# A change to a kernel

A Trainium2 kernel in Tile for eight cores. Each change is traced through the code before it is run; then its result is given, and at the end why.

## The inputs

From the reference program:

~~~python
kernel_name = 'mk_adj_resnorm_d2_adj_r2_e39ee8'
~~~

The reference program's inputs, by name, type and shape, before any split over the cores:

~~~text
x: bfloat16 [4096, 128]
adj: bfloat16 [4096, 4096]
L0_gnn_d_list: bfloat16 [3, 4096]
L0_gnn_weight: bfloat16 [128, 128]
L0_gnn_filt: bfloat16 [3, 4096]
L0_gnn_bias: bfloat16 [128]
L1_gnn_W_in: bfloat16 [128, 128]
L1_gnn_W_out: bfloat16 [128, 128]
~~~

## The kernel

This version passes the check below.

~~~python
from contextlib import ExitStack
import concourse.bass as bass
from concourse import mybir
from concourse.replica_groups import get_cc_xor_peer_info
from concourse.masks import make_identity
F32 = mybir.dt.float32
BF = mybir.dt.bfloat16
ACTF = mybir.ActivationFunctionType
ALU = mybir.AluOpType
AX = mybir.AxisListType
ET = mybir.EngineType
GROUPS = [list(range(8))]
EPS = 1e-5
def input_shard_spec():
    return {}
def kernel(tc, ins, outs):
    nc = tc.nc
    x, adj = ins["x"], ins["adj"]
    w0, wi, wo = ins["L0_gnn_weight"], ins["L1_gnn_W_in"], ins["L1_gnn_W_out"]
    dl, fl, bias = ins["L0_gnn_d_list"], ins["L0_gnn_filt"], ins["L0_gnn_bias"]
    out = outs[0]
    adj_own = adj.rearrange("(q c b a e) j -> c q b a e j", q=4, c=8, b=2, a=32, e=2)
    x_own = x.rearrange("(q c b a e) f -> c q a b (e f)", q=4, c=8, b=2, a=32, e=2)
    x_all = x.rearrange("(q w a e) f -> q a w (e f)", q=4, w=16, a=32, e=2)
    dl_own = dl.rearrange("r (q c s) -> c (r q) s", q=4, c=8)
    fl_own = fl.rearrange("r (q c s) -> c (r q) s", q=4, c=8)
    out_v = out.rearrange("(q c b a e) f -> b q a c (e f)", q=4, c=8, b=2, a=32, e=2)
    with (
        tc.sbuf_pool(name="sb", bufs=1) as sb,
        tc.sbuf_pool(name="tmp", bufs=3) as tmp,
        tc.psum_pool(name="ps", bufs=1) as ps,
    ):
        def bank(n, shape=(128, 512), dt=F32):
            return ps.tile(list(shape), dt, name=f"bank{n}", tag=f"bank{n}")
        L = [
            [(j0, sb.tile([128, 4, n], BF, name=f"L{k}_{j0}")) for j0, n in cols]
            for k, cols in enumerate([((0, 512), (512, 512))] * 4)
        ]
        fill = sb.tile([128, 512], BF, name="fill")
        AT = sb.tile([128, 16, 16, 32], F32, name="AT")
        AN = [[sb.tile([128, 2, 2048], BF, name=f"AN{h}_{b}") for b in range(2)] for h in range(2)]
        AU = [sb.tile([128, 16, 2, 64, 2], BF, name=f"AU{u}") for u in range(2)]
        X = sb.tile([128, 16, 258], BF, name="X")
        XO = sb.tile([128, 4, 128], BF, name="XO")
        Tm = [sb.tile([128, 128], BF, name=f"Tm{k}") for k in range(4)]
        Tall = [sb.tile([128, 8, 128], BF, name=f"Tall{k}") for k in range(4)]
        X1b = [sb.tile([128, 130], BF, name=f"X1b{k}") for k in range(4)]
        X1T = [sb.tile([128, 2, 128], BF, name=f"X1T{h}") for h in range(2)]
        Ym = [sb.tile([128, 2, 128], BF, name=f"Ym{h}") for h in range(2)]
        Yall = [sb.tile([128, 8, 2, 128], BF, name=f"Yall{h}") for h in range(2)]
        Qp = [sb.tile([128, 8, 128], BF, name=f"Qp{q}") for q in range(4)]
        Qall = [sb.tile([128, 8, 128], BF, name=f"Qall{q}") for q in range(4)]
        QT = sb.tile([128, 4, 4, 32], BF, name="QT")
        W0 = sb.tile([128, 128], BF, name="W0")
        WI = sb.tile([128, 128], BF, name="WI")
        WO = sb.tile([128, 130], BF, name="WO")
        wo_in = sb.tile([128, 128], BF, name="wo_in")
        shift = sb.tile([128, 128], BF, name="shift")
        BI = sb.tile([1, 128], BF, name="BI")
        last_row = sb.tile([128, 1], F32, name="last_row")
        ones1 = sb.tile([1, 128], BF, name="ones1")
        ones12 = sb.tile([12, 1], F32, name="ones12")
        ident = sb.tile([128, 128], BF, name="ident")
        D = sb.tile([12, 128], BF, name="D")
        FL = sb.tile([12, 128], BF, name="FL")
        V = sb.tile([12, 128], F32, name="V")
        V2 = sb.tile([12, 2, 2, 4, 32], F32, name="V2")
        M4 = sb.tile([12, 4], F32, name="M4")
        S = sb.tile([128, 4], F32, name="S")
        G = [sb.tile([128, 256], BF, name=f"G{h}") for h in range(2)]
        RD = [sb.tile([128, 128 if k < 2 else 320], BF, name=f"RD{k}") for k in range(4)]
        kd = sb.tile([128, 4, 128], BF, name="kd")
        eps = sb.tile([128, 1], F32, name="eps")
        dmy = sb.tile([128, 1], F32, name="dmy")
        dg = sb.tile([128, 4, 2], F32, name="dg")
        rowdeg = sb.tile([128, 4], F32, name="rowdeg")
        epsd = sb.tile([128, 4], F32, name="epsd")
        rcd = sb.tile([128, 4], F32, name="rcd")
        FA = sb.tile([128, 2, 128], BF, name="FA")
        FB = [sb.tile([128, 128], BF, name=f"FB{u}") for u in range(2)]
        FA_all = sb.tile([128, 8, 2, 128], BF, name="FA_all")
        FB_all = [sb.tile([64, 8, 2, 128], BF, name=f"FB_all{u}") for u in range(2)]
        epsu = sb.tile([128, 2], F32, name="epsu")
        ATb = AT[:].rearrange("p w k c -> p w (k c)").bitcast(BF).rearrange("p w (i e) -> p w e i", e=2)
        def safe_deg(dst, deg):
            n = deg.shape[-1]
            z = tmp.tile([128, n], F32, name=f"z{n}")
            nc.vector.tensor_scalar(out=z[:], in0=deg, scalar1=0.0, scalar2=None, op0=ALU.is_le)
            nc.vector.scalar_tensor_tensor(out=dst, in0=deg, scalar=0.0, in1=z[:], op0=ALU.max, op1=ALU.add)
        def layernorm(srcs, dsts, eps_of, on_act, before_act=None):
            n = len(srcs)
            st = [tmp.tile([128, 6], F32, name=f"st{m}") for m in range(n)]
            mv = [tmp.tile([128, 2], F32, name=f"mv{m}") for m in range(n)]
            sd = [tmp.tile([128, 1], F32, name=f"sd{m}") for m in range(n)]
            rs = [tmp.tile([128, 1], F32, name=f"rs{m}") for m in range(n)]
            nm = tmp.tile([128, 1], F32, name="nm")
            for m in range(n):
                nc.vector.bn_stats(out=st[m][:], in_=srcs[m])
                nc.vector.bn_aggr(out=mv[m][:], in_=st[m][:])
                nc.scalar.activation(out=sd[m][:], in_=mv[m][:, 1:2], func=ACTF.Sqrt, bias=eps_of[m])
            for m in range(n):
                nc.vector.reciprocal(out=rs[m][:], in_=sd[m][:])
                if m in on_act:
                    nc.vector.scalar_tensor_tensor(
                        out=nm[:], in0=mv[m][:, 0:1], scalar=-1.0, in1=rs[m][:], op0=ALU.mult, op1=ALU.mult
                    )
                    if before_act:
                        before_act()
                    nc.scalar.activation(
                        out=dsts[m], in_=srcs[m], func=ACTF.Identity, scale=rs[m][:], bias=nm[:]
                    )
                else:
                    nc.vector.tensor_scalar(
                        out=dsts[m],
                        in0=srcs[m],
                        scalar1=mv[m][:, 0:1],
                        scalar2=rs[m][:],
                        op0=ALU.subtract,
                        op1=ALU.mult,
                    )
        with ExitStack() as stack:
            stack.enter_context(
                tc.manual_schedule(engines={ET.PE, ET.DVE, ET.Activation, ET.SP, ET.Pool})
            )
            nc.vector.memset(X[:, :, 0:1], 1.0)
            nc.vector.memset(X[:, :, 257:258], 1.0)
            nc.vector.memset(eps[:], EPS)
            for q in range(2):
                nc.scalar.dma_start(out=X[32 * q : 32 * q + 32, :, 1:257], in_=x_all[q])
            nc.gpsimd.memset(fill[:], 0.0)
            for t in (FA_all, *FB_all):
                nc.vector.memset(t[:], 0.0)
            cc = stack.enter_context(
                tc.collective(
                    replica_groups=GROUPS,
                    shared_outs=[t[:] for t in (*Tall, *Yall, *Qall, FA_all, *FB_all)],
                    sems=14,
                )
            )
            sems = cc.sems
            n_sent = [0]
            def send(dst, src, **pattern):
                sem = sems[n_sent[0]]
                n_sent[0] += 1
                inc = cc.remote_dma_broadcast_einops(dst[:], src, remote_sem=sem, **pattern)
                cc.wait_inc(sem, inc, acquire=[dst[:]])
            def keep_warm(n, b, cols=512):
                junk = bank(b)
                for _ in range(n):
                    nc.tensor.matmul(junk[:, 0:cols], lhsT=fill[:, 0:128], rhs=fill[:, 0:cols], start=True, stop=True)
            def to_rank0(arm, r):
                chip = arm.logical - arm.logical % 8
                return get_cc_xor_peer_info(chip + r, r, node_id_4=arm.node_id_4)
            def gather(parts):
                mine = sems[n_sent[0] : n_sent[0] + len(parts)]
                n_sent[0] += len(parts)
                for arm in tc.SwitchCoreId([ET.Pool]):
                    me = arm.logical % 8
                    peer = to_rank0(arm, me)
                    for (dst, moves), sem in zip(parts, mine):
                        for to, src in moves(me):
                            cc.remote_dma(
                                to,
                                src,
                                remote_sem=sem,
                                pid=peer.peer_pid,
                                routing_id=peer.peer_routing_id,
                                dma_engine_mask=peer.peer_dma_mask,
                            )
                    if me == 0:
                        inc = sum(to_rank0(arm, r).peer_dma_mask.bit_count() for r in range(8))
                        for (dst, moves), sem in zip(parts, mine):
                            cc.wait_inc(sem, inc * len(moves(0)), acquire=[dst[:]])
            pid_s = nc.sync.partition_id()
            nc.sync.dma_start(out=D[:], in_=dl_own[bass.ds(pid_s, 1)].rearrange("o r s -> (o r) s"))
            nc.sync.dma_start(out=FL[:], in_=fl_own[bass.ds(pid_s, 1)].rearrange("o r s -> (o r) s"))
            def load_cols(k):
                for g, (j0, tile) in enumerate(L[k]):
                    n = tile.shape[-1]
                    for q in range(4):
                        nc.sync.dma_start(
                            out=tile[32 * q : 32 * q + 32, :, :],
                            in_=adj_own[bass.ds(pid_s, 1), :, k // 2, :, k % 2, 1024 * q + j0 : 1024 * q + j0 + n].rearrange(
                                "o q a j -> a (o q) j"
                            ),
                        )
                    if k == 0 and g == 0:
                        for q in (2, 3):
                            nc.sync.dma_start(out=X[32 * q : 32 * q + 32, :, 1:257], in_=x_all[q])
            load_cols(0)
            nc.scalar.activation(out=dmy[:], in_=eps[:], func=ACTF.Sqrt, bias=eps[:])
            for k in (1, 2, 3):
                load_cols(k)
            def load_rows(h, b, q):
                nc.sync.dma_start(
                    out=AN[h][b][32 * q : 32 * q + 32, :, :],
                    in_=adj_own[bass.ds(pid_s, 1), q, b, :, :, 2048 * h : 2048 * h + 2048].rearrange(
                        "o a e j -> (o a) e j"
                    ),
                )
            for q in range(4):
                load_rows(0, 0, q)
            make_identity(nc, ident[:])
            pid_g = nc.gpsimd.partition_id()
            nc.gpsimd.dma_start(out=BI[:], in_=bias[:].unsqueeze(0))
            nc.gpsimd.tensor_copy(
                out=XO[:].rearrange("p (b e) f -> p b (e f)", b=2), in_=X[:, bass.ds(2 * pid_g, 2), 1:257]
            )
            nc.vector.memset(ones1[:], 1.0)
            for k in (2, 3):
                nc.vector.memset(RD[k][:], 0.0)
            nc.vector.memset(ones12[:], 1.0)
            for k in range(4):
                nc.vector.memset(X1b[k][:, 0:1], 1.0)
            nc.vector.tensor_reduce(
                out=M4[:], in_=ident[0:12, 0:12].rearrange("p (r q) -> p q r", r=3), axis=AX.X, op=ALU.add
            )
            keep_warm(12, 4)
            keep_warm(4, 4)
            ups = [None, None]
            n_mm = [0, 0]
            def pass2(k, lo, hi, cores=range(8)):
                h = lo // 256
                if ups[h] is None:
                    ups[h] = bank(2 + 2 * h, (128, 256))
                for c in cores:
                    nc.tensor.matmul(
                        ups[h][:, lo - 256 * h : hi - 256 * h],
                        lhsT=Tall[k][:, c, :],
                        rhs=ATb[:, 2 * c + k // 2, k % 2, lo:hi],
                        start=(n_mm[h] == 0),
                        stop=(k == 3 and c == 7),
                        skip_group_check=True,
                    )
                    n_mm[h] += 1
            def pass1(k, acc, w0, w1):
                for w in range(w0, w1):
                    for e in range(2):
                        nc.tensor.matmul(
                            acc[:, e : e + 129],
                            lhsT=ATb[:, w, e, 128 * k : 128 * k + 128],
                            rhs=X[:, w, 129 * e : 129 * e + 129],
                            skip_group_check=True,
                            start=(w == 0 and e == 0),
                            stop=(w == 15 and e == 1),
                        )
            def col_slice(k, j0):
                at, tile = [t for t in L[k] if t[0] <= j0][-1]
                return tile[:, :, j0 - at : j0 - at + 256]
            def row_scale_inputs():
                nc.vector.tensor_tensor(out=V[:], in0=D[:], in1=D[:], op=ALU.mult)
                nc.vector.tensor_tensor(out=V[:], in0=V[:], in1=FL[:], op=ALU.mult)
                for q in range(4):
                    nc.vector.tensor_scalar(
                        out=V2[:, :, :, q, :],
                        in0=V[:].rearrange("p (b a e) -> p b e a", b=2, e=2),
                        scalar1=M4[:, q : q + 1],
                        scalar2=None,
                        op0=ALU.mult,
                    )
            def row_scale():
                sps = bank(2, (128, 4))
                for k in range(4):
                    nc.tensor.matmul(
                        sps[:, k : k + 1],
                        lhsT=V2[:, k // 2, k % 2].rearrange("p q a -> p (q a)"),
                        rhs=ones12[:],
                        start=True,
                        stop=True,
                    )
                nc.scalar.copy(out=S[:], in_=sps[:])
            acc = None
            zps = [bank(n, (128, 128)) for n in (3, 5, 6, 7)]
            for k in range(4):
                for wq in range(4):
                    nc.vector.transpose(
                        out=AT[:, 4 * wq : 4 * wq + 4, 4 * k : 4 * k + 4, :].rearrange("p w k c -> p k w c"),
                        in_=col_slice(k, 256 * wq)
                        .bitcast(F32)
                        .rearrange("p q (w a) -> p q w a", a=32),
                    )
                    if k == 0 and wq == 1:
                        row_scale_inputs()
                acc = bank(k % 2)
                if k == 0:
                    pass1(k, acc, 0, 8)
                    keep_warm(1, 4)
                    row_scale()
                    for m in range(4):
                        nc.tensor.matmul(zps[m][:], lhsT=ident[:], rhs=XO[:, m, :], start=True, stop=False)
                    pass1(k, acc, 8, 16)
                elif k == 1:
                    pass1(k, acc, 0, 8)
                    keep_warm(1, 4, 256)
                    pass1(k, acc, 8, 16)
                elif k == 2:
                    pass2(0, 0, 256)
                    pass1(k, acc, 0, 8)
                    pass2(0, 256, 384, range(4))
                    pass1(k, acc, 8, 12)
                    pass2(1, 0, 256, range(2))
                    pass1(k, acc, 12, 16)
                else:
                    pass2(0, 256, 384, range(4, 8))
                    pass2(1, 0, 256, range(2, 8))
                    pass2(1, 256, 384, range(4))
                    pass1(k, acc, 0, 8)
                    pass2(1, 256, 384, range(4, 6))
                    pass1(k, acc, 8, 12)
                    pass1(k, acc, 12, 16)
                if k == 0:
                    for m in range(4):
                        nc.tensor.matmul(zps[m][:], lhsT=ones1[:], rhs=BI[:], start=False, stop=False)
                nc.scalar.activation(out=Tm[k][:], in_=acc[:, 1:129], func=ACTF.Copy, scale=S[:, k : k + 1])
                send(Tall[k], Tm[k][:], repeat="R p f -> S p R f")
                nc.scalar.copy(out=dg[:, k, :], in_=acc[:, 0:258].rearrange("p (t s) -> p s t", s=129)[:, 0, :])
            nc.gpsimd.dma_start(out=WI[:], in_=wi[:, :])
            def regroup(u, part, n):
                ws = slice(16 // n * part, 16 // n * part + 16 // n)
                nc.vector.tensor_copy(
                    out=AU[u][:, ws].rearrange("p w k i e -> p w k (i e)"),
                    in_=AT[:, ws, 8:16, :]
                    .rearrange("p w (k v h) c -> p w k v (h c)", k=2, v=2)[:, :, :, u, :]
                    .bitcast(BF),
                )
            regroup(0, 0, 2)
            nc.vector.tensor_copy(out=AN[0][1][0:32, 0, 0:1], in_=AU[0][0:32, 0, 0, 0, 0:1])
            for q in range(4):
                load_rows(0, 1, q)
                if q == 0:
                    nc.sync.dma_start(out=W0[:], in_=w0[:, :])
            for b in range(2):
                for q in range(4):
                    load_rows(1, b, q)
            pass2(1, 256, 384, range(6, 8))
            pass2(0, 384, 512)
            pass2(2, 0, 256)
            pass2(1, 384, 512, range(5))
            pass2(3, 0, 256)
            def evac_update(h):
                nc.scalar.copy(out=G[h][:], in_=ups[h][:])
            def add_update(h):
                for m in range(2):
                    nc.tensor.matmul(
                        zps[2 * h + m][:], lhsT=G[h][:, 128 * m : 128 * m + 128], rhs=W0[:], start=False, stop=True
                    )
            def x1(h, before_act=None):
                layernorm(
                    [zps[2 * h + m][:] for m in range(2)], [X1b[2 * h + m][:, 1:129] for m in range(2)], [eps[:]] * 2, (1,), before_act
                )
            for u, part in ((0, 1), (1, 0), (1, 1)):
                regroup(u, part, 2)
            nc.vector.tensor_copy(out=last_row[:], in_=ident[:, 127:128])
            nc.vector.memset(shift[:, 0:1], 0.0)
            nc.vector.tensor_scalar(
                out=shift[:, 1:128], in0=ident[:, 0:127], scalar1=last_row[:], scalar2=None, op0=ALU.subtract
            )
            evac_update(0)
            pass2(1, 384, 512, range(5, 8))
            pass2(2, 256, 512, range(2))
            add_update(0)
            pass2(2, 256, 512, range(2, 8))
            pass2(3, 256, 512)
            x1(0, lambda: evac_update(1))
            U = {}
            unit_bank = (0, 1, 2, 5, 4, 6, 0, 1)
            def p3out(us, ks):
                for k in ks:
                    for u in us:
                        if k == 0:
                            U[u] = bank(unit_bank[u])
                        nc.tensor.matmul(
                            U[u][:],
                            lhsT=X1b[k][:, 0:128],
                            rhs=AN[u // 4][k // 2][:, k % 2, 512 * (u % 4) : 512 * (u % 4) + 512].rearrange(
                                "p (c a e) -> p c e a", a=32, e=2
                            ),
                            start=(k == 0),
                            stop=(k == 3),
                        )
            def p3out_send(q):
                for m in range(2):
                    (nc.vector.tensor_copy if m and q < 3 else nc.scalar.copy)(
                        out=Qp[q][:, 4 * m : 4 * m + 4, :], in_=U[2 * q + m][:].rearrange("p (c j) -> p c j", c=4)
                    )
                send(Qall[q], Qp[q][:], rearrange="R p S f -> S p R f")
            def y_transpose(h):
                tp = bank(3 + 4 * h, (128, 2, 128), BF)
                for m in range(2):
                    nc.tensor.transpose(tp[:, m, :], X1b[2 * h + m][:, 1:129], ident[:])
                (nc.vector.tensor_copy if h else nc.scalar.copy)(out=X1T[h][:], in_=tp[:])
            def y_mul(h):
                yp = bank(3 + 4 * h, (128, 2, 128))
                for m in range(2):
                    nc.tensor.matmul(yp[:, m, :], lhsT=X1T[h][:, m, :], rhs=WI[:], start=True, stop=True)
                (nc.vector.tensor_copy if h else nc.scalar.copy)(out=Ym[h][:], in_=yp[:])
            def y_send(h):
                send(Yall[h], Ym[h][:], repeat="R p k f -> S p R k f")
            def qsum(q, k0=0, k1=4):
                cols = slice(32 * k0, 32 * k1)
                n = 32 * (k1 - k0)
                t4 = tmp.tile([128, 4, n], BF, name=f"t4_{n}")
                t2 = tmp.tile([128, 2, n], BF, name=f"t2_{n}")
                nc.vector.tensor_tensor(out=t4[:], in0=Qall[q][:, 0:4, cols], in1=Qall[q][:, 4:8, cols], op=ALU.add)
                nc.vector.tensor_tensor(out=t2[:], in0=t4[:, 0:2], in1=t4[:, 2:4], op=ALU.add)
                nc.vector.tensor_tensor(
                    out=QT[:, k0:k1, q, :],
                    in0=t2[:, 0].rearrange("p (k a) -> p k a", a=32),
                    in1=t2[:, 1].rearrange("p (k a) -> p k a", a=32),
                    op=ALU.add,
                )
            p3out((0, 1), (0,))
            add_update(1)
            x1(1)
            dgs = tmp.tile([128, 4], F32, name="dgs")
            nc.vector.tensor_reduce(out=dgs[:], in_=dg[:], axis=AX.X, op=ALU.add)
            safe_deg(rowdeg[:], dgs[:])
            nc.vector.scalar_tensor_tensor(
                out=epsd[:], in0=rowdeg[:], scalar=EPS, in1=rowdeg[:], op0=ALU.mult, op1=ALU.mult
            )
            for u in range(2):
                for e in range(2):
                    nc.sync.dma_start(
                        out=epsu[64 * e : 64 * e + 64, u : u + 1], in_=epsd[64 * u : 64 * u + 64, 2 + e : 3 + e]
                    )
            p3out((2, 3), (0,))
            p3out((0, 1, 2, 3), (1,))
            y_transpose(0)
            p3out((0, 1, 2, 3), (2,))
            y_mul(0)
            y_transpose(1)
            p3out((0, 1), (3,))
            p3out_send(0)
            y_send(0)
            p3out((2, 3), (3,))
            p3out_send(1)
            nc.gpsimd.dma_start(out=wo_in[:], in_=wo[:, :])
            y_mul(1)
            p3out((4, 5), (0,))
            y_send(1)
            p3out((6, 7), (0,))
            p3out((4, 5, 6, 7), (1,))
            qsum(0)
            nc.gpsimd.tensor_copy(out=WO[:, 128:129], in_=ident[:, 0:1])
            for u in range(4, 8):
                p3out((u,), (2, 3))
                if u % 2:
                    p3out_send(u // 2)
            for k in range(4):
                if k < 2:
                    dst, src = RD[k][:], ident[:]
                else:
                    dst = RD[k][:, 64:320].rearrange("p (u v) -> p u v", u=2)[:, :, 0:64]
                    src = ident[:].rearrange("p (u v) -> p u v", u=2)
                nc.scalar.activation(out=dst, in_=src, func=ACTF.Copy, scale=rowdeg[:, k : k + 1])
            ops = {}
            def part_out(k0):
                ops[k0] = ops[k0 + 1] = bank((4, 1)[k0 // 2], (128, 2, 129))
                for k in (k0, k0 + 1):
                    nc.tensor.matmul(
                        ops[k][:, k - k0, :],
                        lhsT=QT[:, k].rearrange("f q a -> f (q a)"),
                        rhs=WO[:, 0:129],
                        start=True,
                        stop=True,
                    )
            def col_degrees():
                deg = [ops[k0][:, :, 128] for k0 in (0, 2)]
                z, g = ([tmp.tile([128, 2], F32, name=f"c{v}{m}") for m in range(2)] for v in "zg")
                for m in range(2):
                    nc.vector.tensor_scalar(out=z[m][:], in0=deg[m], scalar1=0.0, scalar2=None, op0=ALU.is_le)
                for m in range(2):
                    nc.vector.scalar_tensor_tensor(
                        out=g[m][:], in0=deg[m], scalar=0.0, in1=z[m][:], op0=ALU.max, op1=ALU.add
                    )
                for m in range(2):
                    nc.vector.reciprocal(out=rcd[:, 2 * m : 2 * m + 2], in_=g[m][:])
            accs = [None] * 4
            n_in = [0] * 4
            def own_rows(k, w, e):
                if k < 2:
                    return ATb[:, w, e, 128 * k : 128 * k + 128]
                return AU[k - 2][:].rearrange("p w k i e -> p w e (k i)")[:, w, e, :]
            def p3in(k, k2s, cores=range(8)):
                if accs[k] is None:
                    accs[k] = bank((2, 5, 3, 7)[k], (128, 128))
                for k2 in k2s:
                    for c in cores:
                        nc.tensor.matmul(
                            accs[k][:],
                            lhsT=own_rows(k, 2 * c + k2 // 2, k2 % 2),
                            rhs=Yall[k2 // 2][:, c, k2 % 2, :],
                            start=(n_in[k] == 0),
                            stop=(n_in[k] == 32),
                            skip_group_check=True,
                        )
                        n_in[k] += 1
            def p3in_rest(k):
                n_in[k] += 1
                last = n_in[k] == 33
                for e in (0, 1) if k > 1 else (0,):
                    u = 192 if k == 3 else 64
                    nc.tensor.matmul(
                        accs[k][:],
                        lhsT=RD[2 + e][:, u - 64 * e : u - 64 * e + 128] if k > 1 else RD[k][:],
                        rhs=kd[:, 2 + e if k > 1 else k, :],
                        start=False,
                        stop=last and (k < 2 or e == 1),
                        skip_group_check=True,
                    )
            def kd_sum(k):
                nc.vector.scalar_tensor_tensor(
                    out=kd[:, k, :],
                    in0=ops[k][:, k % 2, 0:128],
                    scalar=rcd[:, k : k + 1],
                    in1=X1b[k][:, 1:129],
                    op0=ALU.mult,
                    op1=ALU.add,
                )
            ln = {}
            def ln_stats(k):
                st = tmp.tile([128, 6], F32, name="fst")
                mv = tmp.tile([128, 2], F32, name="fmv")
                sd = tmp.tile([128, 1], F32, name="fsd")
                rs = tmp.tile([128, 1], F32, name="frs")
                ln[k] = st, mv, sd, rs
                nc.vector.bn_stats(out=st[:], in_=accs[k][:])
            def ln_sd(k):
                st, mv, sd, rs = ln[k]
                nc.vector.bn_aggr(out=mv[:], in_=st[:])
                nc.scalar.activation(out=sd[:], in_=mv[:, 1:2], func=ACTF.Sqrt, bias=(epsd[:, k : k + 1] if k < 2 else epsu[:, k - 2 : k - 1]))
            def ln_recip(k):
                st, mv, sd, rs = ln[k]
                nc.vector.reciprocal(out=rs[:], in_=sd[:])
            def ln_apply(k, on_act):
                st, mv, sd, rs = ln[k]
                dst = FA[:, k, :] if k < 2 else FB[k - 2][:]
                if on_act:
                    nm = tmp.tile([128, 1], F32, name="fnm")
                    nc.vector.scalar_tensor_tensor(
                        out=nm[:], in0=mv[:, 0:1], scalar=-1.0, in1=rs[:], op0=ALU.mult, op1=ALU.mult
                    )
                    nc.scalar.activation(out=dst, in_=accs[k][:], func=ACTF.Identity, scale=rs[:], bias=nm[:])
                else:
                    nc.vector.tensor_scalar(
                        out=dst, in0=accs[k][:], scalar1=mv[:, 0:1], scalar2=rs[:], op0=ALU.subtract, op1=ALU.mult
                    )
            qsum(1)
            qsum(2)
            qsum(3)
            p3in(0, (0, 1))
            p3in(1, (0, 1))
            p3in(0, (2, 3))
            wps = bank(6, (128, 128))
            nc.tensor.matmul(wps[:], lhsT=shift[:], rhs=wo_in[:], start=True, stop=True)
            nc.scalar.copy(out=WO[:, 0:128], in_=wps[:])
            p3in(1, (2, 3))
            part_out(0)
            part_out(2)
            col_degrees()
            p3in(2, (0, 1))
            p3in(2, (2,), range(4))
            kd_sum(0)
            kd_sum(1)
            p3in_rest(0)
            p3in_rest(1)
            p3in(2, (2,), range(4, 8))
            p3in(2, (3,))
            kd_sum(2)
            ln_stats(0)
            ln_stats(1)
            ln_sd(0)
            ln_sd(1)
            kd_sum(3)
            p3in(3, (0,))
            p3in_rest(2)
            p3in(3, (1, 2))
            p3in_rest(3)
            p3in(3, (3,))
            ln_recip(0)
            ln_recip(1)
            ln_apply(0, True)
            ln_apply(1, False)
            ln_stats(2)
            ln_sd(2)
            ln_recip(2)
            ln_apply(2, False)
            ln_stats(3)
            ln_sd(3)
            ln_recip(3)
            ln_apply(3, False)
            def unit_moves(u):
                return lambda me: [(FB_all[u][:, me, e, :], FB[u][64 * e : 64 * e + 64, :]) for e in range(2)]
            gather([(FA_all, lambda me: [(FA_all[:, me], FA[:])])])
            gather([(FB_all[u], unit_moves(u)) for u in range(2)])
            for h, q, src in [(0, q, FA_all[32 * q : 32 * q + 32]) for q in range(4)] + [
                (1, q, FB_all[q // 2][32 * (q % 2) : 32 * (q % 2) + 32]) for q in range(4)
            ]:
                (nc.scalar if h and q % 2 else nc.sync).dma_start(
                    out=out_v[h, q], in_=src.rearrange("p c e f -> p c (e f)")
                )
~~~

## The check

Each version is built for the chip and then run in the instruction-level simulator with its race detector on. The run must end, and the outputs must be finite and agree with the reference within bounds. A version can fail by a data race, a semaphore race, a deadlock, NaN or inf, wrong values, a read of memory that it has not written, or a refusal by the build. The simulator fills memory that was never written with NaN and refuses most reads of bytes that still belong to an earlier tile. Tile gives a tile its slot at its first write; tiles of one tag take their slots in the order in which the code first writes them, while other ready work may be reordered; a deadlock over slots is found when the kernel is built.

## Change 1, to the kernel above

~~~diff
--- before.py
+++ after.py
@@ -38,7 +38,7 @@
         ]
         fill = sb.tile([128, 512], BF, name="fill")
         AT = sb.tile([128, 16, 16, 32], F32, name="AT")
-        AN = [[sb.tile([128, 2, 2048], BF, name=f"AN{h}_{b}") for b in range(2)] for h in range(2)]
+        AN = [[sb.tile([128, 2, 512], BF, name=f"AN{u}_{b}") for b in range(2)] for u in range(8)]
         AU = [sb.tile([128, 16, 2, 64, 2], BF, name=f"AU{u}") for u in range(2)]
         X = sb.tile([128, 16, 258], BF, name="X")
         XO = sb.tile([128, 4, 128], BF, name="XO")
@@ -191,15 +191,15 @@
             nc.scalar.activation(out=dmy[:], in_=eps[:], func=ACTF.Sqrt, bias=eps[:])
             for k in (1, 2, 3):
                 load_cols(k)
-            def load_rows(h, b, q):
+            def load_rows(u, b):
                 nc.sync.dma_start(
-                    out=AN[h][b][32 * q : 32 * q + 32, :, :],
-                    in_=adj_own[bass.ds(pid_s, 1), q, b, :, :, 2048 * h : 2048 * h + 2048].rearrange(
-                        "o a e j -> (o a) e j"
+                    out=AN[u][b][:].rearrange("(q a) e j -> q a e j", q=4),
+                    in_=adj_own[bass.ds(pid_s, 1), :, b, :, :, 512 * u : 512 * u + 512].rearrange(
+                        "o q a e j -> (o q) a e j"
                     ),
                 )
-            for q in range(4):
-                load_rows(0, 0, q)
+            for u in range(4):
+                load_rows(u, 0)
             make_identity(nc, ident[:])
             pid_g = nc.gpsimd.partition_id()
             nc.gpsimd.dma_start(out=BI[:], in_=bias[:].unsqueeze(0))
@@ -324,14 +324,11 @@
                     .bitcast(BF),
                 )
             regroup(0, 0, 2)
-            nc.vector.tensor_copy(out=AN[0][1][0:32, 0, 0:1], in_=AU[0][0:32, 0, 0, 0, 0:1])
-            for q in range(4):
-                load_rows(0, 1, q)
-                if q == 0:
+            nc.vector.tensor_copy(out=AN[0][1][:, 0, 0:1], in_=AU[0][:, 0, 0, 0, 0:1])
+            for u, b in [(u, 1) for u in range(4)] + [(u, b) for b in range(2) for u in range(4, 8)]:
+                load_rows(u, b)
+                if (u, b) == (0, 1):
                     nc.sync.dma_start(out=W0[:], in_=w0[:, :])
-            for b in range(2):
-                for q in range(4):
-                    load_rows(1, b, q)
             pass2(1, 256, 384, range(6, 8))
             pass2(0, 384, 512)
             pass2(2, 0, 256)
@@ -357,9 +354,9 @@
             )
             evac_update(0)
             pass2(1, 384, 512, range(5, 8))
-            pass2(2, 256, 512, range(2))
+            pass2(2, 256, 512, range(3))
             add_update(0)
-            pass2(2, 256, 512, range(2, 8))
+            pass2(2, 256, 512, range(3, 8))
             pass2(3, 256, 512)
             x1(0, lambda: evac_update(1))
             U = {}
@@ -372,7 +369,7 @@
                         nc.tensor.matmul(
                             U[u][:],
                             lhsT=X1b[k][:, 0:128],
-                            rhs=AN[u // 4][k // 2][:, k % 2, 512 * (u % 4) : 512 * (u % 4) + 512].rearrange(
+                            rhs=AN[u][k // 2][:, k % 2, :].rearrange(
                                 "p (c a e) -> p c e a", a=32, e=2
                             ),
                             start=(k == 0),
@@ -409,7 +406,7 @@
                     in1=t2[:, 1].rearrange("p (k a) -> p k a", a=32),
                     op=ALU.add,
                 )
-            p3out((0, 1), (0,))
+            p3out((0, 1, 2), (0,))
             add_update(1)
             x1(1)
             dgs = tmp.tile([128, 4], F32, name="dgs")
@@ -423,7 +420,7 @@
                     nc.sync.dma_start(
                         out=epsu[64 * e : 64 * e + 64, u : u + 1], in_=epsd[64 * u : 64 * u + 64, 2 + e : 3 + e]
                     )
-            p3out((2, 3), (0,))
+            p3out((3,), (0,))
             p3out((0, 1, 2, 3), (1,))
             y_transpose(0)
             p3out((0, 1, 2, 3), (2,))
@@ -567,21 +564,20 @@
             p3in(2, (2,), range(4, 8))
             p3in(2, (3,))
             kd_sum(2)
+            kd_sum(3)
             ln_stats(0)
             ln_stats(1)
             ln_sd(0)
             ln_sd(1)
-            kd_sum(3)
-            p3in(3, (0,))
             p3in_rest(2)
-            p3in(3, (1, 2))
+            p3in(3, (0, 1, 2))
             p3in_rest(3)
             p3in(3, (3,))
+            ln_stats(2)
             ln_recip(0)
             ln_recip(1)
             ln_apply(0, True)
             ln_apply(1, False)
-            ln_stats(2)
             ln_sd(2)
             ln_recip(2)
             ln_apply(2, False)
~~~

### Trace

1. The diff, hunk by hunk.
 - `AN` goes from 2x2 tiles of [128, 2, 2048] to 8x2 tiles of [128, 2, 512] BF in pool `sb`.
 - `load_rows(u, b)` issues one SP DMA per tile through `"(q a) e j -> q a e j"`; four early calls have b=0.
 - The one-element DVE copy into `AN[0][1]` covers 128 partitions; 12 later loads follow, with W0 after (0,1).
 - `pass2(2, 256, 512, ...)` is split at 3 rather than 2 around `add_update(0)`.
 - The `rhs` of `p3out` indexes `AN[u][k // 2]`.
 - Unit 2 with k=0 moves ahead of `add_update(1)`; bank 2.
 - `kd_sum(3)` moves up, `p3in(3, (0,))` moves behind `p3in_rest(2)`, and `ln_stats(2)` moves ahead of `ln_recip(0)`; `kd`, banks 3 and 7, tags `fst`/`fmv`/`fsd`/`frs`.

2. Space. Before: 4 tiles x 2 x 2048 x 2 B = 32768 B per partition. After: 16 tiles x 2 x 512 x 2 B = 32768 B. No growth.

3. DRAM source. `adj_own[bass.ds(pid_s, 1), :, b, :, :, 512u : 512u+512]` has dims o=1, q=4, a=32, e=2, j=512. Grouping `(o q)` with o=1 gives q=4 at a step of 1024 rows, since below q stand c=8, b=2, a=32, e=2. The a step is 2 rows and the e step is 1 row. For u=0 the columns are 0..511, for u=4 2048..2559, for u=7 3584..4095, so all stay within 4096. The old code put (q, a) at partition 32q+a; the new view puts it at q*32+a. The contents per partition are the same.

4. Destination form. The view is [4, 32, 2, 512], with q stepping 32 partitions and a stepping one. Suspicion: does this meet the warning in the Trainium skill's DMA page, that an SBUF-side pattern whose non-leading dim steps whole partitions mis-addresses because the partition comes from dim 0 only? As literally written, dim 1 does step partitions. What differs from that page's `(k p) f -> p k f` example is the order: q then a is the natural order, and 32 x one row followed by one row is exactly one uniform run of 128 partitions. The e and j dims are likewise one run of 1024 elements. So the destination collapses without permutation to partition step 1, count 128, and only the DRAM side needs separate q and a dims. Whether the builder collapses it is not in the printed lines. In flat addressing the split and the collapsed form name identical bytes: q=0,a=0 is partition 0; q=1,a=31 is partition 63; q=3,a=31 is partition 127. This remains the one open risk: an uncollapsed dim 0 of 4 would be wrong on the chip.

5. Descriptor limit. Each DMA writes 128 x 2 runs of 1024 B, 256 runs in all. Even on 4 engines that is 64 per engine, far below the 65,535 of the DMA page.

6. Gate copy. `AN[0][1][:, 0, 0:1]` is read from `AU[0][:, 0, 0, 0, 0:1]`. `regroup(0, 0, 2)` directly before it writes `AU[0][:, 0:8]` on all 128 partitions, so w=0 is written everywhere. Both are DVE instructions on Tile tiles, so the read-after-write gets its semaphore. `load_rows(0, 1)` overwrites the cell and is ordered after the copy. The other 11 loads have no tile dependency on it, but their tiles are fresh. SP issues them in program order, and each needs only its own completion wait at its matmul.

7. Is every `AN` tile filled before its read? Loads: (0..3,0), then (0..3,1), then (4..7,0), then (4..7,1), 16 tiles. `p3out` reads `AN[u][0]` for k=0,1 and `AN[u][1]` for k=2,3. For unit 5 the old columns were h=1, 512..1023, absolute 2560..3071; the new tile 5 starts at 512*5=2560. For unit 7, 2048+1536=3584=512*7. The slice `[:, k % 2, :]` is [128, 512], and `(c a e)` = 8*32*2 = 512. These agree.

8. `pass2` split. Cores 0..2, then 3..7, still give 8 matmuls for k=2. For h=1, `start` was already used at `pass2(0, 256, 384, range(4))`, so `n_mm[1]` is nonzero here. The stop at k=3, c=7 stays last. `add_update(0)` between them writes banks 3 and 5, not bank 4, and its G[0] comes from `evac_update(0)`, already ahead of it on ACT.

9. Unit 2 early. `U[2]` takes bank 2, whose former tile is `ups[0]`. Its last reader is `evac_update(0)`, issued before `add_update(0)`. First-write order for bank 2 is sps, ups[0], U[2], accs[0], unchanged. The matmul needs X1b[0], written by DVE in `x1(0)`, whose banks 3 and 5 were finished by `add_update(0)`. Could PE waiting on this block `x1(0)`? `evac_update(1)` inside it waits for `pass2(3, 256, 512)`, which precedes `p3out` on PE. No cycle. Unit 3 (bank 5) still comes after `add_update(1)`, when zps[1] is being read by `x1(0)`; that read does not depend on unit 3. Units 0, 1, 2, 3 each get k=0 exactly once, with `start=True` in their own banks.

10. `kd_sum(3)` early. It reads `ops[3]` (bank 1), `rcd` and X1b[3]: `part_out(2)`, `col_degrees()` and `x1(1)` are all earlier. `p3in_rest(2)` reads `kd[:, 2]` and `kd[:, 3]`; both DVE writes now precede `ln_stats(0)`, so PE waits on neither statistic. `ln_stats(0)` needs `p3in_rest(0)`, already ahead on PE.

11. Counts. `n_in[2]`: 16 + 4 + 4 + 8 = 32; `p3in_rest(2)` makes 33 and stops at e=1. `n_in[3]`: 24 after `(0, 1, 2)`, 25 after the rest, then 8 more; the last matmul sees 32 and stops. The first has `n_in[3]==0`, so `start=True` precedes `p3in_rest(3)`. Bank 7's former tile, `yp` of h=1, was evacuated before `y_send(1)`.

12. `ln_stats(2)` early. Tags `fst`, `fmv`, `fsd` and `frs` have 3 slots. Sets 0, 1 and 2 are live together, which fits exactly. Set 3 is first written in `ln_stats(3)`, after `ln_apply(0)`, `ln_apply(1)` and `ln_apply(2)` on DVE. Its `fst` slot was last read by `ln_sd(0)`. `fmv` and `frs` of set 0 are last read by ACT in `ln_apply(0)` or by DVE before it, which need nothing later. `ln_stats(2)` waits for `p3in_rest(2)`, which waits only on `kd_sum(3)`, earlier on DVE. It reads bank 3 while PE fills bank 7, so there is no bank conflict.

13. Sends and semaphores. No `send` or `gather` moves; `sems=14` serves 4 Tall + 2 Yall + 4 Qall + 1 + 2 = 13, unchanged. W0 still loads before `add_update(0)` can run.

14. Weighing. The orders, counts, banks, slots and columns all close. The riskiest new access is `out=AN[u][b][:].rearrange("(q a) e j -> q a e j", q=4)`: it names the 128 partitions in natural order, so it is one uniform partition run with the bytes the matmuls expect. If the split were carried into the instruction uncollapsed, wrong contents or a refusal would follow. The printed lines favour a correct fill, so the forecast is a pass with that reservation.

Verdict before the run: it passes the check (chance of passing: 72 in 100).

### Result

The version read memory that it had not written, or went out of bounds.

~~~text
concourse.bass_interp.WorkerFailure: Worker process crashed during simulation: 1 (exit code 1), 2 (exit code 1), 3 (exit code 1), 4 (exit code 1), 5 (exit code 1), 6 (exit code 1), 7 (exit code 1), 8 (exit code 1)
Worker 1 raised ValueError: AN0_0_113: access pattern [[32768, 4], [512, 64], [1, 512]] at element offset 0, with 2-byte elements, spans bytes [0, 65536) of each partition, counted from the tensor's first byte there, but the tensor's bytes there are [0, 2048). On trn2 a run past the end does not wrap into the next partition: it lands on whatever is allocated after the tensor in the same one. Keep the access inside the tensor, or allocate one tensor that covers the whole range
(The other workers' errors are in this exception's `raised`, and on stderr.)
~~~

## Trying a fix

Step 4 named this fault as its open risk. The message gives AN0_0_113 the pattern [[32768, 4], [512, 64], [1, 512]]: dim 0 holds q alone, while a merged with e spans 65536 bytes of a 2048-byte row. Each quarter needs its own DMA, with 32 partitions in dim 0.

~~~diff
--- before.py
+++ after.py
@@ -193,10 +193,11 @@
                 load_cols(k)
             def load_rows(u, b):
-                nc.sync.dma_start(
-                    out=AN[u][b][:].rearrange("(q a) e j -> q a e j", q=4),
-                    in_=adj_own[bass.ds(pid_s, 1), :, b, :, :, 512 * u : 512 * u + 512].rearrange(
-                        "o q a e j -> (o q) a e j"
-                    ),
-                )
+                for q in range(4):
+                    nc.sync.dma_start(
+                        out=AN[u][b][32 * q : 32 * q + 32, :, :],
+                        in_=adj_own[bass.ds(pid_s, 1), q, b, :, :, 512 * u : 512 * u + 512].rearrange(
+                            "o a e j -> (o a) e j"
+                        ),
+                    )
             for u in range(4):
                 load_rows(u, 0)
~~~

Each DMA now starts at partition 32q, takes 32 partitions from dim 0 and stays within 2048 bytes of each, the form of the passing kernel. Four quarters fill every tile, so the matmuls read only written bytes. The 16 loads become 64, with no more space used. The crash hid the moved p3out, kd_sum and ln_stats calls, whose orders and slots close in the trace; a second fault there is the remaining risk. Chance of passing: 90 in 100.

The patched version passed the check.

The pass confirms that the four-quarter loads fill `AN` and that the moved calls hold in this combination; no hunk ran alone, and the patched version was not run on a chip. The patch cures the fault and keeps the 16 per-unit tiles, but gives up one DMA per tile: 64 loads replace 16. "Each quarter needs its own DMA" is too strong: the rule asks only for the partitions in dim 0.

## Why change 1 failed

The deciding rule is on the Trainium skill's SBUF and DMA pages: only dim 0 of an access pattern chooses partitions, and later dims run on inside the same one. Before the change, `32 * q : 32 * q + 32` in each DMA kept the plain partition dim first. The fault would show on a chip too: the DMA page says such a load builds, runs and puts data in unrelated SBUF bytes.

The trace in hindsight. Step 4 reached the deciding line and cited the right warning, then set it aside: "the destination collapses without permutation to partition step 1, count 128". Nothing printed says that q and a are merged back; the only support was that both forms name the same flat addresses, a reading that the chip does not share. The DMA page's example was also dismissed for its dim order, although its rule covers any non-leading dim that steps partitions.

Step 3's close, that "the new view puts it at q*32+a" with the same contents per partition, fails for the same reason: in the lowered pattern only q chooses a partition. Step 7's column arithmetic is right, but its claim that every tile is filled rests on that close. Step 6 says that `load_rows(0, 1)` overwrites the cell that the gate copy wrote on all 128 partitions; the lowered pattern reaches that cell only on the four partitions that q names. Step 5's descriptor count stands for the change as traced, since the lowered pattern is also 4 x 64 = 256 runs of 512 elements.

Step 14 kept the doubt but weighted it towards a pass, and its "so it is one uniform partition run with the bytes the matmuls expect" repeats the false step. The result contradicts none of the column, bank and count checks in the other steps, and the patched version keeps the same column slice and leaves the bank and count lines alone.

To carry over. When a change merges per-quadrant DMAs into one, check that the SBUF side keeps every partition in dim 0 of its access pattern, and do any blocking on the DRAM side or with separate DMAs; equal flat addresses do not make a split partition dim legal.
